# A change to a kernel

A Trainium2 kernel in Tile. Each change is traced through the code before it is run; then its result is given, and at the end why.

## The inputs

The reference program's inputs, by name, type and shape:

~~~text
L0_attn_x: float32 [16, 512, 128]
L0_attn_Wq: float32 [128, 128]
L0_attn_Wk: float32 [128, 32]
L0_attn_Wv: float32 [128, 32]
L0_attn_Wo: float32 [128, 128]
L0_ffn_Win: float32 [128, 64]
L0_ffn_bin_: float32 [64]
L0_ffn_W1: float32 [64, 16]
L0_ffn_b1: float32 [64, 16]
L0_ffn_W2: float32 [64, 16]
L0_ffn_b2: float32 [64]
L0_ffn_Wout: float32 [64, 128]
L0_ffn_bout: float32 [128]
L1_attn_W_toP: float32 [128, 64]
L1_attn_W_U: float32 [128, 64, 4]
L1_attn_W_F: float32 [128, 64]
L1_attn_W_V: float32 [64, 4]
L1_attn_W_lam: float32 [64, 64]
L1_attn_B_mat: float32 [64, 64]
L1_attn_C_mat: float32 [64, 64]
L1_attn_W_fromP: float32 [64, 128]
L1_ffn_gate_w: float32 [8, 128]
L1_ffn_w1: float32 [8, 128, 512]
L1_ffn_w2: float32 [8, 512, 128]
~~~

## The kernel

This version passes the check below. Parts that the changes do not touch are left out, as marked.

~~~python
from contextlib import ExitStack
import concourse.bass as bass
import concourse.tile as tile
from concourse import mybir
from concourse.masks import make_causal_mask, make_identity
from concourse._compat import with_exitstack
F32 = mybir.dt.float32
U32 = mybir.dt.uint32
BF16 = mybir.dt.bfloat16
F16 = mybir.dt.float16
AF = mybir.ActivationFunctionType
ALU = mybir.AluOpType
AX = mybir.AxisListType
P = 128
S = 512
NT = S // P
D = 128
M = 64
HALF = 8
HD = 8
NR = 4
NG = 4
NH = NR * NG
NQP = 10
NKP = 3
MXR = 96
E = 8
F = 512
NF = F // P
CAP = 128
GB = 8
LATE = 25
AHEAD = 5
EPS = 1e-5
NEG = -1.0e30
LOWEST = -3.0e38
# ... lines 37 to 46 left out
):
    nc = tc.nc
    B = x_in.shape[0]
    PSUM = bass.MemoryType.PSUM
    const = ctx.enter_context(tc.tile_pool(name="const", bufs=1))
    x = []
    for b in range(B):
        xt = const.tile([P, NT, D], F32, name=f"x{b}")
        x.append(xt)
    def load(b):
        nc.sync.dma_start(out=x[b], in_=x_in[b].rearrange("(c p) d -> p c d", p=P))
    load(0)
    xnd = [tc.dram_tile([S, D], F32, name=f"xnd{b}") for b in range(B)]
    ident = const.tile([P, P], F32, name="ident")
    make_identity(nc, ident)
    mhalf = const.tile([P, NT], F32, name="mhalf")
    nc.gpsimd.memset(mhalf, -0.5)
    gate_sb = const.tile([E, D], F32, name="gate_sb")
    gateT = const.tile([D, E], F32, name="gateT")
    NG2 = B // GB
    scores = [const.tile([P, NT, GB, E], F32, name=f"scores{g}") for g in range(NG2)]
    tokT = [const.tile([CAP, GB * E], F32, name=f"tokT{g}") for g in range(NG2)]
    tokI = [const.tile([CAP, GB * E], U32, name=f"tokI{g}") for g in range(NG2)]
    gainT = [const.tile([CAP, GB * E], F32, name=f"gainT{g}") for g in range(NG2)]
    with ExitStack() as ph:
        cst = ph.enter_context(tc.tile_pool(name="p1_const", bufs=1))
        small = ph.enter_context(tc.tile_pool(name="p1_small", bufs=4))
        w2p = ph.enter_context(tc.tile_pool(name="p1_w2", bufs=2))
        w1p = ph.enter_context(tc.tile_pool(name="p1_w1", bufs=1))
        vap = ph.enter_context(tc.tile_pool(name="p1_va", bufs=3))
        hp = ph.enter_context(tc.tile_pool(name="p1_h", bufs=5))
        ptp = ph.enter_context(tc.tile_pool(name="p1_pt", bufs=2))
        mm = ph.enter_context(tc.tile_pool(name="p1_mm", bufs=2, space=PSUM))
        avp = ph.enter_context(tc.tile_pool(name="p1_av", bufs=1, space=PSUM))
        kap = ph.enter_context(tc.tile_pool(name="p1_ka", bufs=1, space=PSUM))
        scp = ph.enter_context(tc.tile_pool(name="p1_sc", bufs=2, space=PSUM))
        stp = ph.enter_context(tc.tile_pool(name="p1_st", bufs=2, space=PSUM))
        qkp = ph.enter_context(tc.tile_pool(name="qk", bufs=1))
        rtp = ph.enter_context(tc.tile_pool(name="rt", bufs=1))
        center = cst.tile([D, D], F32, name="center")
        nc.vector.tensor_scalar_add(center, ident, -1.0 / D)
        win = cst.tile([D, 2, M], F32, name="win")
        binc = cst.tile([P, 1], F32, name="binc")
        kw1 = cst.tile([P, HALF], F32, name="kw1")
        kb1 = cst.tile([P, HALF], F32, name="kb1")
        kw2 = cst.tile([P, HALF], F32, name="kw2")
# ... lines 93 to 97 left out
        kb2 = cst.tile([M, 1], F32, name="kb2")
        nc.scalar.dma_start(out=kb2, in_=kb2_in.unsqueeze(1))
        wout = cst.tile([P, D], F32, name="wout")
        nc.scalar.dma_start(out=wout, in_=wout_in.unsqueeze(0).to_broadcast([2, M, D]))
        bout = cst.tile([1, D], F32, name="bout")
        nc.scalar.dma_start(out=bout, in_=bout_in.unsqueeze(0))
        nc.scalar.dma_start(out=gate_sb, in_=gate_in)
        rbias = cst.tile([P, HALF], F32, name="rbias")
        w2w = cst.tile([P, HALF, D], F32, name="w2w")
        ones = cst.tile([1, P], F32, name="ones1")
        onec = cst.tile([P, 1], F32, name="onec")
        kcr = cst.tile([1, D], F32, name="kcr")
        kcst = cst.tile([P, D], F32, name="kcst")
        KR = NR * HD
        wq = cst.tile([D, NH, HD], F32, name="wq")
        nc.sync.dma_start(out=wq, in_=wq_in.rearrange("k (h d) -> k h d", d=HD))
        wk = cst.tile([D, 2, NR, HD], F32, name="wk")
        nc.sync.dma_start(out=wk[:, 0, :, :], in_=wk_in.rearrange("k (h d) -> k h d", d=HD))
        wv = cst.tile([D, KR], F32, name="wv")
        nc.sync.dma_start(out=wv, in_=wv_in)
        wo = cst.tile([D, D], F32, name="wo")
        nc.sync.dma_start(out=wo, in_=wo_in)
        rope = cst.tile([P, 2, S], F32, name="rope")
# ... lines 121 to 124 left out
        wqr = cst.tile([D, NH, HD], F32, name="wqr")
        identb = cst.tile([P, P], BF16, name="identb")
        causal = cst.tile([P, S], BF16, name="causal")
        below = cst.tile([P, S], BF16, name="below")
        own = causal[:, S - P : S]
        QP = [qkp.tile([P, NG, S], BF16, name=f"qp{i}", tag=f"qp{i}") for i in range(NQP)]
        KP = [qkp.tile([P, NR, S], BF16, name=f"kp{i}", tag=f"kp{i}") for i in range(NKP)]
        ROWS = slice(0, MXR + 3)
        def packed(b):
            return [QP[(NR * b + r) % NQP] for r in range(NR)], KP[b % NKP]
        wlam = cst.tile([P, P], F32, name="wlam")
        nc.gpsimd.memset(wlam, 0.0)
        for a in range(2):
            rows = slice(a * M, (a + 1) * M)
            nc.sync.dma_start(out=wlam[rows, rows], in_=wlam_in)
        wf = cst.tile([D, M], F32, name="wf")
        nc.sync.dma_start(out=wf, in_=wf_in)
        lbias = cst.tile([P, 1], F32, name="lbias")
        wb = cst.tile([D, M], F32, name="wb")
        wx = cst.tile([D, D], F32, name="wx")
        wc = cst.tile([P, D], F32, name="wc")
        ph.enter_context(tc.manual_schedule(engines={
            mybir.EngineType.PE, mybir.EngineType.Activation, mybir.EngineType.DVE, mybir.EngineType.Pool}))
        def step(g):
            return g is not None and next(g, g) is not g
        def run(g):
            while step(g):
                pass
        held, kan_held = [0], [0]
        def bank(shape, dtype, name):
            while held[0] == 2:
                yield
            held[0] += 1
            return mm.tile(shape, dtype, name=name, tag="mm")
        def freed():
            held[0] -= 1
        def together(*gs):
            got, live = [None] * len(gs), list(enumerate(gs))
            while live:
                left = []
                for i, g in live:
                    try:
                        next(g)
                        left.append((i, g))
                    except StopIteration as end:
                        got[i] = end.value
                live = left
                if live:
                    yield
            return got
        def norm(xt, name="kan_xT", pool=None, whole=False):
            st = small.tile([P, NT, 6], F32, name="ln_st")
            mv = small.tile([P, NT, 2], F32, name="ln_mv")
            for c in range(NT):
                nc.vector.bn_stats(out=st[:, c, :], in_=xt[:, c, :])
            yield
            for c in range(NT):
                nc.vector.bn_aggr(out=mv[:, c, :], in_=st[:, c, :])
            rstd = small.tile([P, NT], F32, name="ln_rstd")
            nc.gpsimd.tensor_scalar_add(rstd, mv[:, :, 1], EPS)
            nc.gpsimd.tensor_tensor(rstd, rstd, mhalf, ALU.pow)
            yield
            yield
            xl = w2p.tile([P, NT, D], F32, name="kan_x")
            if whole:
                for c in range(NT):
                    nc.vector.tensor_scalar(xl[:, c, :], xt[:, c, :], mv[:, c, 0:1], rstd[:, c : c + 1],
                                            ALU.subtract, ALU.mult)
            else:
                nc.vector.tensor_mul(xl, xt, rstd.unsqueeze(2).to_broadcast([P, NT, D]))
            yield
            yield
            xT = yield from turned(xl, name, pool or w2p)
            return xl, xT
        def turned(src, name, pool):
            ps = yield from bank([P, NT, P], F32, "ps_t")
            for c in range(NT):
                nc.tensor.transpose(ps[:, c, :], src[:, c, :], ident)
            yield
            dst = pool.tile([P, S], F32, name=name)
            nc.scalar.copy(dst, ps.rearrange("p c q -> p (c q)"))
            freed()
            yield
            return dst
        def kan(b):
            _, xT = yield from norm(x[b])
            ps = yield from bank([P, S], F32, "ps_s")
            nc.tensor.matmul(ps, lhsT=win.rearrange("d a m -> d (a m)"), rhs=xT, start=True, stop=True)
            yield
            sk = w2p.tile([P, S], F32, name="kan_s")
            nc.scalar.copy(sk, ps)
            freed()
            yield
            while kan_held[0]:
                yield
            kan_held[0] = 1
            po = kap.tile([P, NT, D], F32, name="ps_ko")
            hs = []
            for t in range(HALF + 1):
                if t < HALF:
                    h = hp.tile([P, S], F32, name="kan_h")
                    nc.scalar.activation(h, sk, AF.Relu, bias=rbias[:, t : t + 1], scale=kw1[:, t : t + 1])
                    hs.append(h)
                if t == 1:
                    nc.gpsimd.tensor_tensor(x[b], x[b], kcst.unsqueeze(1).to_broadcast([P, NT, D]), ALU.add)
                if t > 0:
                    u = t - 1
                    for c in range(NT):
                        nc.tensor.matmul(po[:, c, :], lhsT=hs[u][:, bass.ts(c, P)], rhs=w2w[:, u, :],
                                         start=(u == 0 and c == 0), stop=(u == HALF - 1), skip_group_check=True)
                yield
                yield
            nc.vector.tensor_add(x[b], po, x[b])
            kan_held[0] = 0
            yield
        def parts(r, dst, copies):
            copies(dst[:, 0, :], r)
            yield
            nc.gpsimd.tensor_tensor(r, r, dst[:, 0, :], ALU.subtract)
            yield
            copies(dst[:, 1, :], r)
            yield
            nc.gpsimd.tensor_tensor(dst[:, 2, :], r, dst[:, 1, :], ALU.subtract)
            yield
        def spread(part, heads, name):
            scr = tc.dram_tile([3, HD, heads, S], BF16, name=name)
            for i in range(3):
                nc.sync.dma_start(out=scr[i].rearrange("d h t -> h d t"), in_=part[:, i, :])
            return scr
        def attn_in(b, st):
            _, xT = yield from norm(x[b])
            pk = yield from bank([2 * KR, S], F32, "ps_pk")
            nc.tensor.matmul(pk, lhsT=wk.rearrange("k w h d -> k (w h d)"), rhs=xT, start=True, stop=True)
            yield
            ka = w1p.tile([KR, S], F32, name="rope_ka")
            nc.vector.tensor_mul(ka, pk[0:KR, :], rope[0:KR, 0, :])
            kb = w1p.tile([KR, S], F32, name="rope_kb")
            nc.vector.tensor_mul(kb, pk[KR : 2 * KR, :], rope[KR : 2 * KR, 1, :])
            freed()
            pa = yield from bank([P, S], F32, "ps_pa")
            nc.tensor.matmul(pa, lhsT=wq.rearrange("k h d -> k (h d)"), rhs=xT, start=True, stop=True)
            yield
            nc.gpsimd.tensor_tensor(ka, ka, kb, ALU.add)
            ta = w1p.tile([P, S], F32, name="rope_a")
            nc.vector.tensor_mul(ta, pa, rope[:, 0, :])
            freed()
            pb = yield from bank([P, S], F32, "ps_pb")
            nc.tensor.matmul(pb, lhsT=wqr.rearrange("k h d -> k (h d)"), rhs=xT, start=True, stop=True)
            yield
            tb = w1p.tile([P, S], F32, name="rope_b")
            nc.vector.tensor_mul(tb, pb, rope[:, 1, :])
            freed()
            pv = yield from bank([P, NT, KR], F32, "ps_v")
            for c in range(NT):
                nc.tensor.matmul(pv[:, c, :], lhsT=xT[:, bass.ts(c, P)], rhs=wv, start=True, stop=True)
            yield
            nc.gpsimd.tensor_tensor(ta, ta, tb, ALU.add)
            kpart = w1p.tile([KR, 3, S], BF16, name="kpart")
            kp_steps = parts(ka, kpart, nc.gpsimd.tensor_copy)
            step(kp_steps)
            va = vap.tile([P, NT, NR, 32], F32, name="va")
            nc.gpsimd.memset(va[:, :, :, HD:32], 0.0)
            nc.gpsimd.memset(va[:, :, :, HD : HD + 1], 1.0)
            nc.vector.tensor_copy(va[:, :, :, 0:HD], pv.rearrange("p c (r d) -> p c r d", d=HD))
            freed()
            st["va"] = va
            yield
            qpart = w1p.tile([P, 3, S], BF16, name="qpart")
            qp_steps = parts(ta, qpart, nc.scalar.copy)
            while step(qp_steps):
                step(kp_steps)
                yield
            run(kp_steps)
            qp, kp = packed(b)
            ks = spread(kpart, NR, f"ks{b}")
            qs = spread(qpart, NH, f"qs{b}")
            N = 3 * HD
            for j in range(3):
                nc.sync.dma_start(
                    out=kp[j * N : (j + 1) * N, :, :],
                    in_=ks[j].rearrange("d r t -> d (r t)").unsqueeze(0).to_broadcast([3, HD, NR * S]),
                )
            for r in range(NR):
                while taken[0] < NR * b + r - NQP + 1:
                    yield
                src = qs[:, :, r * NG : (r + 1) * NG, :].rearrange("i d h t -> (i d) (h t)")
                nc.sync.dma_start(out=qp[r][0 : 3 * N, :, :],
                                  in_=src.unsqueeze(0).to_broadcast([3, N, NG * S]))
            yield
        def centered(ps, w):
            ps = ps[:, 0 : w.shape[1]]
            nc.tensor.matmul(ps, lhsT=center, rhs=w, start=True, stop=True)
            nc.vector.tensor_copy(w, ps)
        def center_win():
            psc = yield from bank([P, 2 * M], F32, "ps_kc0")
            centered(psc, win.rearrange("d a m -> d (a m)"))
            freed()
        def prepare():
            nc.vector.scalar_tensor_tensor(rbias, in0=kw1, scalar=binc, in1=kb1, op0=ALU.mult, op1=ALU.add)
            nc.gpsimd.memset(ones, 1.0)
            nc.gpsimd.memset(onec, 1.0)
            psc = yield from bank([1, D], F32, "ps_kc")
            nc.tensor.matmul(psc, lhsT=kb2, rhs=wout[0:M, :], start=True, stop=True)
            nc.vector.tensor_add(kcr, psc, bout)
            freed()
            yield
            psc = yield from bank([P, D], F32, "ps_kc2")
            nc.tensor.matmul(psc, lhsT=ones, rhs=kcr, start=True, stop=True)
            nc.vector.tensor_scalar_mul(kcst, psc, 0.5)
            freed()
            for u in range(HALF):
                nc.vector.tensor_scalar(w2w[:, u, :], wout, kw2[:, u : u + 1], 0.5, ALU.mult, ALU.mult)
                if u == HALF // 2:
                    yield
            yield
# ... lines 340 to 365 left out
        filling = [True]
        def kan_in(b):
            if b not in begun_in:
                begun_in.add(b)
                yield from kan(b)
                through.add(b)
            while b not in through:
                yield
        def forward():
            for b in range(2, B):
                if filling[0]:
                    yield from kan_in(b)
        def stage_in(b, st):
            late = b in through
            yield from kan_in(b)
            for _ in range(LATE if late else 0):
                yield
            yield from attn_in(b, st)
        BANKS = [(3, (0,)), (3, (1,)), (3, (2,)), (3, (3,)), (2, (0,)), (2, (1,)), (2, (2,)), (2, (3,)),
                 (1, (0, 1)), (1, (2, 3)), (0, (0, 1, 2, 3))]
        def in_bank(ps, gs):
            return ps.rearrange("p (u w) -> p u w", w=S // len(gs))
        def maxima(b, st):
            qp, kp = packed(b)
            for half in range(2):
                maxs = w2p.tile([P, NT, NH // 2], F32, name="maxs")
                for r in (2 * half, 2 * half + 1):
                    for c, gs in BANKS:
                        n = (c + 1) * P
                        v = in_bank(scp.tile([P, S], F32, name="ps_sc"), gs)
                        alone = len(gs) == 1
                        if not alone:
                            nc.tensor.matmul(v[:, :, n - P : n], lhsT=identb,
                                             rhs=own.unsqueeze(1).to_broadcast([P, len(gs), P]),
                                             start=True, stop=False, skip_group_check=True)
                        for u, g in enumerate(gs):
                            nc.tensor.matmul(v[:, u, 0:n], lhsT=qp[r][0 : 9 * HD, g, bass.ts(c, P)],
                                             rhs=kp[0 : 9 * HD, r, 0:n],
                                             start=alone, stop=(u == len(gs) - 1), skip_group_check=True)
                        h = (r % 2) * NG + gs[0]
                        if alone:
                            nc.vector.tensor_tensor_reduce(
                                below[:, 0:n], v[:, 0, 0:n], causal[:, S - n : S], 1.0, LOWEST,
                                ALU.add, ALU.max, accum_out=maxs[:, c, h : h + 1],
                            )
                        else:
                            nc.vector.tensor_reduce(maxs[:, c, h : h + len(gs)], v[:, :, 0:n], AX.X, ALU.max)
                        yield
                sides.append(max_rows(b, half, maxs))
        def max_rows(b, half, maxs):
            H2 = NH // 2
            ms = w2p.tile([P, NT, 3, H2], BF16, name="ms")
            r = w2p.tile([P, NT, H2], F32, name="ms_r")
            nc.vector.tensor_scalar_mul(ms[:, :, 0, :], maxs, -1.0)
            nc.vector.scalar_tensor_tensor(r, in0=maxs, scalar=-1.0, in1=ms[:, :, 0, :],
                                           op0=ALU.mult, op1=ALU.subtract)
            nc.vector.tensor_copy(ms[:, :, 1, :], r)
            nc.vector.tensor_sub(ms[:, :, 2, :], r, ms[:, :, 1, :])
            yield
            yield
            pm = yield from bank([3 * H2, NT, P], BF16, "ps_m")
            for c in range(NT):
                nc.tensor.transpose(pm[:, c, :], ms[:, c, :, :].rearrange("p i h -> p (i h)"), identb)
            yield
            mr = w2p.tile([3 * H2, S], BF16, name="mr")
            nc.vector.tensor_copy(mr, pm.rearrange("p c q -> p (c q)"))
            freed()
            scr = tc.dram_tile([3, H2, S], BF16, name=f"ms{b}_{half}")
            nc.sync.dma_start(out=scr.rearrange("i h t -> (i h) t"), in_=mr)
            for k in range(2):
                nc.sync.dma_start(out=packed(b)[0][2 * half + k][MXR : MXR + 3, :, :],
                                  in_=scr[:, k * NG : (k + 1) * NG, :])
            yield
        OFF = [0, 512, 896, 1152]
        def weights(b, st):
            qp, kp = packed(b)
            st["pt"] = {}
            for r in range(NR):
                pt = ptp.tile([P, NG, 1280], F32, name="pt")
                st["pt"][r] = pt
                for c, gs in BANKS:
                    c = NT - 1 - c
                    n = S - c * P
                    v = in_bank(stp.tile([P, S], F32, name="ps_st"), gs)
                    for u, g in enumerate(gs):
                        nc.tensor.matmul(v[:, u, 0:n], lhsT=kp[ROWS, r, bass.ts(c, P)],
                                         rhs=qp[r][ROWS, g, c * P : S], start=True, stop=True)
                    o = pt[:, gs[0] : gs[0] + len(gs), OFF[c] : OFF[c] + n]
                    nc.scalar.activation(o, v[:, :, 0:n], AF.Exp, scale=HD ** -0.5)
                    dg = o[:, :, 0:P]
                    nc.gpsimd.affine_select(out=dg, in_=dg, compare_op=ALU.is_ge, fill=0.0, base=0,
                                            pattern=[[0, len(gs)], [1, P]], channel_multiplier=-1)
                    if c == NT - 1:
                        taken[0] = NR * b + r + 1
                    yield
        def outputs(b, st, r):
            pt, va, y = st["pt"].pop(r), st["va"], st["y"]
            for _ in range(4):
                yield
            po = avp.tile([P, S], F32, name="ps_av")
            for c in range(NT):
                n = S - c * P
                for g in range(NG):
                    nc.tensor.matmul(po[32 * g : 32 * g + 32, c * P : S], lhsT=va[:, c, r, :],
                                     rhs=pt[:, g, OFF[c] : OFF[c] + n], start=(c == 0), stop=(c == NT - 1))
                if c in (0, NT - 1):
                    yield
            oT = w2p.tile([P, NT, P], F32, name="oT")
            nc.scalar.copy(oT.rearrange("p c q -> p (c q)"), po)
            yield
            pq = yield from bank([P, NT, NG, 32], F32, "ps_oq")
            for c in range(NT):
                nc.tensor.transpose(pq[:, c, :, :].rearrange("p r w -> p (r w)"), oT[:, c, :], ident)
            yield
            rd = small.tile([P, NT, NG, 1], F32, name="rden")
            nc.vector.reciprocal(rd, pq[:, :, :, HD : HD + 1])
            nc.vector.tensor_mul(y[:, :, r, :, :], pq[:, :, :, 0:HD], rd.to_broadcast([P, NT, NG, HD]))
            freed()
            st["out"].append(r)
            yield
        def stage_out(b, st):
            yT = yield from turned(st["y"].rearrange("p c r g d -> p c (r g d)"), "yT", w1p)
            po = yield from bank([P, NT, D], F32, "ps_o")
            for c in range(NT):
                nc.tensor.matmul(po[:, c, :], lhsT=yT[:, bass.ts(c, P)], rhs=wo, start=True, stop=True)
            yield
            nc.vector.tensor_add(x[b], po, x[b])
            freed()
            yield
            yield from kan(b)
            yield from gated(0, b)
        scored = [0, 0]
        routed = set()
        done = [0]
        hurry = [False]
        def gated(k, b):
            xn, xT = yield from norm(x[b], whole=True)
            nc.sync.dma_start(out=xnd[b].rearrange("(c p) d -> p c d", p=P), in_=xn)
            ps = yield from bank([P, NT, E], F32, "ps_g")
            for c in range(NT):
                nc.tensor.matmul(ps[:, c, :], lhsT=xT[:, bass.ts(c, P)], rhs=gateT, start=True, stop=True)
            yield
            nc.vector.tensor_copy(scores[b // GB][:, :, b % GB, :], ps)
            freed()
            scored[k] += 1
            yield
        def routing(k, g):
            while scored[k] < (g + 1) * GB:
                yield
            N = GB * E
            sc3 = scores[g].rearrange("p c b e -> p (c b) e")
            mx = rtp.tile([P, NT * GB], F32, name="mx")
            probs = rtp.tile([P, NT, N], F32, name="probs")
# ... lines 519 to 526 left out
            sm = rtp.tile([P, NT * GB], F32, name="sm")
# ... lines 528 to 536 left out
            wk = rtp.tile([N, S], F32, name="wk")
            nc.vector.tensor_copy(wk, ps.rearrange("n c q -> n (c q)"))
            freed()
            gain = rtp.tile([N, CAP], F32, name="gain")
            tok = rtp.tile([N, CAP], U32, name="tok")
            for i in range(CAP // 8):
                m8 = gain[:, bass.ts(i, 8)]
                for op in range(3):
                    if op == 0:
                        nc.vector.max(out=m8, in_=wk)
                    elif op == 1:
                        nc.vector.max_index(tok[:, bass.ts(i, 8)], m8, wk)
                    else:
                        nc.vector.match_replace(out=wk, in_to_replace=m8, in_values=wk, imm_value=-1.0)
                    yield
                    if not hurry[0]:
                        yield
                        yield
                        yield
            tokf = rtp.tile([N, CAP], F32, name="tokf")
# ... lines 557 to 567 left out
            yield
        final = [(NR * (B - 1) + r) % NQP for r in range(NR)]
        mw1, mw2, xgs, xins = [], [], [], []
        def expert_weights():
            homes = [f"qp{i}" for i in range(NQP) if i not in final]
            homes += [f"kp{i}" for i in range(NKP) if i != (B - 1) % NKP]
            for e in range(0, E, 2):
                w1 = qkp.tile([D, 2, F], F32, name=f"mw1_{e}", tag=homes[e])
                w2 = qkp.tile([P, 2, NF, D], F32, name=f"mw2_{e}", tag=homes[e + 1])
                for i in range(2):
                    nc.sync.dma_start(out=w1[:, i, :], in_=mw1_in[e + i])
                    nc.sync.dma_start(out=w2[:, i, :, :], in_=mw2_in[e + i].rearrange("(c p) d -> p c d", p=P))
                    mw1.append(w1[:, i, :])
                    mw2.append(w2[:, i, :, :])
        order = [(k, b, e) for k in range(2) for b in range(B) for e in range(E)]
        begun, fetched, moved = [0], [0], [0]
        def fetch():
            for i, (k, b, e) in enumerate(order):
                g, n = b // GB, (b % GB) * E + e
                while (k, g) not in routed or i >= moved[0] + 2 * E or taken[0] < NR * (B - 1) + min(i // E, 1) + 1:
                    yield
                if i in (0, E):
                    xgs.append(qkp.tile([CAP, E, D], F32, name=f"xg{i}", tag=f"qp{final[i // E]}"))
                nc.gpsimd.indirect_dma_start(
                    out=xgs[i // E % 2][:, e, :], out_offset=None, in_=xnd[b],
                    in_offset=bass.IndirectOffsetOnAxis(ap=tokI[g][:, n : n + 1], axis=0),
                )
                fetched[0] += 1
                yield
        def dispatch():
            while taken[0] < NR * B:
                yield
            for i, (k, b, e) in enumerate(order):
                while i >= fetched[0] or i > begun[0] + AHEAD:
                    yield
                if i in (0, E):
                    xins.append(qkp.tile([D, E, CAP], F32, name=f"xin{i}", tag=f"qp{final[2 + i // E]}"))
# ... lines 605 to 611 left out
        def experts():
            mo = ptp.tile([P, 10, S], F32, name="mo", tag="pt")
            hs = [mo[:, i, :].rearrange("p (f j) -> p f j", f=NF) for i in range(4)]
            rest = [mo[:, 4, bass.ts(i, D)] for i in range(4)]
            def half(i, dtype):
                return mo[:, i // 2, i % 2 * (S // 2) : (i % 2 + 1) * (S // 2)].bitcast(dtype)
            sels = [half(14 + i, BF16) for i in range(4)]
# ... lines 619 to 625 left out
            while begun[0] < len(order) or any(line):
                now = None
                if begun[0] < moved[0]:
# ... lines 629 to 632 left out
                    pst = scp.tile([P, NF, CAP], F32, name="ps_h", tag="ps_sc")
# ... lines 634 to 641 left out
                if line[1]:
# ... lines 643 to 645 left out
                    py = stp.tile([CAP, D], F32, name="ps_y", tag="ps_st")
# ... lines 647 to 657 left out
                if line[3]:
                    k, b, e, u = line[3]
                    if e == 0:
                        acc = avp.tile([P, NT, D], F32, name="acc", tag="ps_av")
# ... lines 662 to 674 left out
        def folded():
            tmp = w2p.tile([P, 2, M, 4], F32, name="wu", tag="kan_s")
# ... lines 677 to 680 left out
            tm2 = w2p.tile([P, S], F32, name="wtmp", tag="oT")
# ... lines 682 to 715 left out
        def recurrence(pair):
            half = [slice(a * M, (a + 1) * M) for a in range(2)]
            rows = (2 * pair, 2 * pair + 1)
            xTs = yield from together(*(norm(x[b], f"rope_{'ab'[a]}", w1p, True) for a, b in enumerate(rows)))
            xTs = [xT for _, xT in xTs]
            pf = yield from bank([P, S], F32, "ps_f")
            for a in range(2):
                nc.tensor.matmul(pf[half[a], :], lhsT=wf, rhs=xTs[a], start=True, stop=True)
            yield
            fg = w2p.tile([P, S], F32, name="fg", tag="kan_s")
            nc.scalar.activation(fg, pf, AF.Tanh, scale=0.5)
            freed()
            yield
            pl = yield from bank([P, S], F32, "ps_l")
            nc.tensor.matmul(pl, lhsT=wlam, rhs=fg, start=True, stop=True)
            yield
            lam = w2p.tile([P, S], F32, name="lam", tag="oT")
            nc.scalar.activation(lam, pl, AF.Tanh, bias=lbias, scale=0.25)
            freed()
            yield
            nc.vector.tensor_scalar(lam, lam, 0.5, 0.5, ALU.mult, ALU.add)
            pu = yield from bank([P, S], F32, "ps_u")
            for a in range(2):
                nc.tensor.matmul(pu[half[a], :], lhsT=wb, rhs=xTs[a], start=True, stop=True)
            yield
            s = w2p.tile([P, S], F32, name="s", tag="y")
            nc.vector.tensor_tensor_scan(s, lam, pu, 0.0, ALU.mult, ALU.add)
            freed()
            yield
            def leave(a, b):
                po = yield from bank([P, NT, D], F32, "ps_h2")
                for c in range(NT):
                    nc.tensor.matmul(po[:, c, :], lhsT=xTs[a][:, bass.ts(c, P)], rhs=wx, start=True, stop=False)
                    nc.tensor.matmul(po[:, c, :], lhsT=s[half[a], bass.ts(c, P)], rhs=wc[half[a], :],
                                     start=False, stop=True)
                    if c == 1:
                        yield
                yield
                nc.vector.tensor_add(x[b], po, x[b])
                freed()
                yield
                yield from gated(1, b)
            yield from together(*(leave(a, b) for a, b in enumerate(rows)))
        def recurrences():
            while scored[0] < B:
                yield
            for pair in range(B // 2):
                while done[0] < 2 * pair + 2:
                    yield
                yield from recurrence(pair)
        taken = [0]
        sts = [dict() for _ in range(B)]
        sides = []
        TURNS = NR * len(BANKS)
        def turn():
            sides[:] = [g for g in sides if step(g)]
        def finish(*gs):
            while any(g in sides for g in gs):
                turn()
        run(center_win())
        first = stage_in(0, sts[0])
        for _ in range(8):
            step(first)
        sides.append(prepare())
        sides.append(first)
        for _ in range(12):
            turn()
        second = stage_in(1, sts[1])
        sides.append(second)
        sides.append(forward())
        finish(first, second)
        into = second
        for b in range(-1, B):
            if b == 2:
                sides.append(folded())
                sides.extend(routing(k, g) for k in range(2) for g in range(NG2))
            if b == B - 1:
                expert_weights()
                sides.append(fetch())
            filling[0] = b < 0
            wts = weights(b, sts[b]) if b >= 0 else None
            mxs = maxima(b + 1, sts[b + 1]) if b + 1 < B else None
            if b >= 0:
                sts[b]["y"] = w2p.tile([P, NT, NR, NG, HD], F32, name="y")
                sts[b]["out"] = []
            for i in range(TURNS):
                step(wts)
                step(mxs)
                if b >= 0 and i and i % len(BANKS) == 0:
                    sides.append(outputs(b, sts[b], i // len(BANKS) - 1))
                if b > 0 and i == 13:
                    sides.append(stage_out(b - 1, sts[b - 1]))
                if b + 3 < B and i == TURNS - 12:
                    ahead = stage_in(b + 3, sts[b + 3])
                    sides.append(ahead)
                turn()
            step(mxs)
            if b >= 0:
                sides.append(outputs(b, sts[b], NR - 1))
            if b + 2 < B:
                finish(into)
                into = ahead
        hurry[0] = True
        while len(sts[B - 1]["out"]) < NR:
            turn()
        sides.append(stage_out(B - 1, sts[B - 1]))
        sides.append(recurrences())
        main = experts()
        while step(main):
            turn()
_INS = [
# ... lines 827 to 833 left out
_OUTS = [((16, 512, 128), "float32")]
def _constants():
    import numpy as np
    f = np.float32
    half = HD // 2
    inv = (f(1.0) / np.power(f(10000.0), np.arange(half, dtype=f) / f(half))).astype(f)
    fr = (np.arange(S, dtype=f)[None, :] * inv[:, None]).astype(f)
    cos, sin = np.cos(fr).astype(f), np.sin(fr).astype(f)
    d = np.arange(P) % HD
    rope = np.stack([cos[d % half], np.where((d < half)[:, None], -sin[d % half], sin[d % half])], axis=1)
    w = np.arange(P) % 32
    rows = np.stack(
# ... lines 846 to 848 left out
def kernel(**inputs):
# ... lines 850 to 853 left out
    from concourse.bass_utils import run_bass_kernel_spmd as _run
    nc = _bacc.Bacc("TRN2", target_bir_lowering=False, num_devices=1)
    given = {name: _np.ascontiguousarray(inputs[name]) for name in _INS}
    given.update(_constants())
    arrays, args = {}, []
    for name, a in given.items():
        arrays[f"in_{name}_dram"] = a
        args.append(nc.dram_tensor(f"in_{name}_dram", a.shape, _mybir.dt.from_np(a.dtype), kind="ExternalInput").ap())
    for i, (shape, dtype) in enumerate(_OUTS):
        dt = _mybir.dt.from_np(_np.dtype(dtype))
        args.append(nc.dram_tensor(f"out_{i}_dram", shape, dt, kind="ExternalOutput").ap())
# ... lines 865 to 870 left out
~~~

## The check

Each version is built for the chip and then run in the instruction-level simulator with its race detector on. The run must end, and the outputs must be finite and agree with the reference within bounds. A version can fail by a data race, a semaphore race, a deadlock, NaN or inf, wrong values, a read of memory that it has not written, or a refusal by the build. The simulator fills memory that was never written with NaN and refuses most reads of bytes that still belong to an earlier tile. Tile gives a tile its slot at its first write; tiles of one tag take their slots in the order in which the code first writes them, while other ready work may be reordered; a deadlock over slots is found when the kernel is built.

## Change 1, to the kernel above

~~~diff
--- before.py
+++ after.py
@@ -150,6 +150,17 @@
         def run(g):
             while step(g):
                 pass
+        RATE = {"pe": 1.0, "dve": 0.65, "act": 0.75, "pool": 1.0}
+        MOST = {"pe": 1.5, "dve": 1.0, "act": 1.2, "pool": 1.5}
+        room, paced = dict(MOST), [False]
+        def need(**work):
+            while paced[0] and any(room[e] + 0.25 < min(w, MOST[e]) for e, w in work.items()):
+                yield
+            for e, w in work.items():
+                room[e] -= w
+        def refill():
+            for e in room:
+                room[e] = min(room[e] + RATE[e], MOST[e])
         held, kan_held = [0], [0]
         def bank(shape, dtype, name):
             while held[0] == 2:
@@ -175,9 +186,11 @@
         def norm(xt, name="kan_xT", pool=None, whole=False):
             st = small.tile([P, NT, 6], F32, name="ln_st")
             mv = small.tile([P, NT, 2], F32, name="ln_mv")
+            yield from need(dve=1.1)
             for c in range(NT):
                 nc.vector.bn_stats(out=st[:, c, :], in_=xt[:, c, :])
             yield
+            yield from need(dve=0.6, pool=1.4)
             for c in range(NT):
                 nc.vector.bn_aggr(out=mv[:, c, :], in_=st[:, c, :])
             rstd = small.tile([P, NT], F32, name="ln_rstd")
@@ -185,12 +198,16 @@
             nc.gpsimd.tensor_tensor(rstd, rstd, mhalf, ALU.pow)
             yield
             yield
+            yield
             xl = w2p.tile([P, NT, D], F32, name="kan_x")
             if whole:
                 for c in range(NT):
+                    if c % 2 == 0:
+                        yield from need(dve=0.85)
                     nc.vector.tensor_scalar(xl[:, c, :], xt[:, c, :], mv[:, c, 0:1], rstd[:, c : c + 1],
                                             ALU.subtract, ALU.mult)
             else:
+                yield from need(dve=0.8)
                 nc.vector.tensor_mul(xl, xt, rstd.unsqueeze(2).to_broadcast([P, NT, D]))
             yield
             yield
@@ -198,10 +215,12 @@
             return xl, xT
         def turned(src, name, pool):
             ps = yield from bank([P, NT, P], F32, "ps_t")
+            yield from need(pe=0.55)
             for c in range(NT):
                 nc.tensor.transpose(ps[:, c, :], src[:, c, :], ident)
             yield
             dst = pool.tile([P, S], F32, name=name)
+            yield from need(act=0.6)
             nc.scalar.copy(dst, ps.rearrange("p c q -> p (c q)"))
             freed()
             yield
@@ -209,9 +228,11 @@
         def kan(b):
             _, xT = yield from norm(x[b])
             ps = yield from bank([P, S], F32, "ps_s")
+            yield from need(pe=0.9)
             nc.tensor.matmul(ps, lhsT=win.rearrange("d a m -> d (a m)"), rhs=xT, start=True, stop=True)
             yield
             sk = w2p.tile([P, S], F32, name="kan_s")
+            yield from need(act=0.6)
             nc.scalar.copy(sk, ps)
             freed()
             yield
@@ -221,6 +242,12 @@
             po = kap.tile([P, NT, D], F32, name="ps_ko")
             hs = []
             for t in range(HALF + 1):
+                work = {"act": 0.8} if t < HALF else {}
+                if t > 0:
+                    work["pe"] = 0.9
+                if t == 1:
+                    work["pool"] = 1.25
+                yield from need(**work)
                 if t < HALF:
                     h = hp.tile([P, S], F32, name="kan_h")
                     nc.scalar.activation(h, sk, AF.Relu, bias=rbias[:, t : t + 1], scale=kw1[:, t : t + 1])
@@ -234,16 +261,21 @@
                                          start=(u == 0 and c == 0), stop=(u == HALF - 1), skip_group_check=True)
                 yield
                 yield
+            yield from need(dve=0.7)
             nc.vector.tensor_add(x[b], po, x[b])
             kan_held[0] = 0
             yield
-        def parts(r, dst, copies):
+        def parts(r, dst, copies, **work):
+            yield from need(**work)
             copies(dst[:, 0, :], r)
             yield
+            yield from need(pool=1.15)
             nc.gpsimd.tensor_tensor(r, r, dst[:, 0, :], ALU.subtract)
             yield
+            yield from need(**work)
             copies(dst[:, 1, :], r)
             yield
+            yield from need(pool=1.3)
             nc.gpsimd.tensor_tensor(dst[:, 2, :], r, dst[:, 1, :], ALU.subtract)
             yield
         def spread(part, heads, name):
@@ -254,34 +286,45 @@
         def attn_in(b, st):
             _, xT = yield from norm(x[b])
             pk = yield from bank([2 * KR, S], F32, "ps_pk")
+            yield from need(pe=0.9)
             nc.tensor.matmul(pk, lhsT=wk.rearrange("k w h d -> k (w h d)"), rhs=xT, start=True, stop=True)
             yield
             ka = w1p.tile([KR, S], F32, name="rope_ka")
+            yield from need(dve=0.7)
             nc.vector.tensor_mul(ka, pk[0:KR, :], rope[0:KR, 0, :])
             kb = w1p.tile([KR, S], F32, name="rope_kb")
+            yield from need(dve=0.7)
             nc.vector.tensor_mul(kb, pk[KR : 2 * KR, :], rope[KR : 2 * KR, 1, :])
             freed()
             pa = yield from bank([P, S], F32, "ps_pa")
+            yield from need(pe=0.9)
             nc.tensor.matmul(pa, lhsT=wq.rearrange("k h d -> k (h d)"), rhs=xT, start=True, stop=True)
             yield
+            yield from need(pool=1.25)
             nc.gpsimd.tensor_tensor(ka, ka, kb, ALU.add)
             ta = w1p.tile([P, S], F32, name="rope_a")
+            yield from need(dve=0.7)
             nc.vector.tensor_mul(ta, pa, rope[:, 0, :])
             freed()
             pb = yield from bank([P, S], F32, "ps_pb")
+            yield from need(pe=0.9)
             nc.tensor.matmul(pb, lhsT=wqr.rearrange("k h d -> k (h d)"), rhs=xT, start=True, stop=True)
             yield
             tb = w1p.tile([P, S], F32, name="rope_b")
+            yield from need(dve=0.7)
             nc.vector.tensor_mul(tb, pb, rope[:, 1, :])
             freed()
             pv = yield from bank([P, NT, KR], F32, "ps_v")
+            yield from need(pe=0.9)
             for c in range(NT):
                 nc.tensor.matmul(pv[:, c, :], lhsT=xT[:, bass.ts(c, P)], rhs=wv, start=True, stop=True)
             yield
+            yield from need(pool=1.25)
             nc.gpsimd.tensor_tensor(ta, ta, tb, ALU.add)
             kpart = w1p.tile([KR, 3, S], BF16, name="kpart")
-            kp_steps = parts(ka, kpart, nc.gpsimd.tensor_copy)
+            kp_steps = parts(ka, kpart, nc.gpsimd.tensor_copy, pool=0.6)
             step(kp_steps)
+            yield from need(dve=0.3, pool=0.55)
             va = vap.tile([P, NT, NR, 32], F32, name="va")
             nc.gpsimd.memset(va[:, :, :, HD:32], 0.0)
             nc.gpsimd.memset(va[:, :, :, HD : HD + 1], 1.0)
@@ -290,11 +333,8 @@
             st["va"] = va
             yield
             qpart = w1p.tile([P, 3, S], BF16, name="qpart")
-            qp_steps = parts(ta, qpart, nc.scalar.copy)
-            while step(qp_steps):
-                step(kp_steps)
-                yield
-            run(kp_steps)
+            qp_steps = parts(ta, qpart, nc.scalar.copy, act=0.6)
+            yield from together(kp_steps, qp_steps)
             qp, kp = packed(b)
             ks = spread(kpart, NR, f"ks{b}")
             qs = spread(qpart, NH, f"qs{b}")
@@ -411,23 +451,28 @@
                         else:
                             nc.vector.tensor_reduce(maxs[:, c, h : h + len(gs)], v[:, :, 0:n], AX.X, ALU.max)
                         yield
-                sides.append(max_rows(b, half, maxs))
+                urgent.append(max_rows(b, half, maxs))
         def max_rows(b, half, maxs):
             H2 = NH // 2
+            yield from need(dve=0.45)
             ms = w2p.tile([P, NT, 3, H2], BF16, name="ms")
             r = w2p.tile([P, NT, H2], F32, name="ms_r")
             nc.vector.tensor_scalar_mul(ms[:, :, 0, :], maxs, -1.0)
             nc.vector.scalar_tensor_tensor(r, in0=maxs, scalar=-1.0, in1=ms[:, :, 0, :],
                                            op0=ALU.mult, op1=ALU.subtract)
+            yield
+            yield from need(dve=0.45)
             nc.vector.tensor_copy(ms[:, :, 1, :], r)
             nc.vector.tensor_sub(ms[:, :, 2, :], r, ms[:, :, 1, :])
             yield
             yield
             pm = yield from bank([3 * H2, NT, P], BF16, "ps_m")
+            yield from need(pe=0.3)
             for c in range(NT):
                 nc.tensor.transpose(pm[:, c, :], ms[:, c, :, :].rearrange("p i h -> p (i h)"), identb)
             yield
             mr = w2p.tile([3 * H2, S], BF16, name="mr")
+            yield from need(dve=0.4)
             nc.vector.tensor_copy(mr, pm.rearrange("p c q -> p (c q)"))
             freed()
             scr = tc.dram_tile([3, H2, S], BF16, name=f"ms{b}_{half}")
@@ -464,6 +509,8 @@
                 yield
             po = avp.tile([P, S], F32, name="ps_av")
             for c in range(NT):
+                if c < 2:
+                    yield from need(pe=1.0 if c == 0 else 1.4)
                 n = S - c * P
                 for g in range(NG):
                     nc.tensor.matmul(po[32 * g : 32 * g + 32, c * P : S], lhsT=va[:, c, r, :],
@@ -471,13 +518,16 @@
                 if c in (0, NT - 1):
                     yield
             oT = w2p.tile([P, NT, P], F32, name="oT")
+            yield from need(act=0.6)
             nc.scalar.copy(oT.rearrange("p c q -> p (c q)"), po)
             yield
             pq = yield from bank([P, NT, NG, 32], F32, "ps_oq")
+            yield from need(pe=0.5)
             for c in range(NT):
                 nc.tensor.transpose(pq[:, c, :, :].rearrange("p r w -> p (r w)"), oT[:, c, :], ident)
             yield
             rd = small.tile([P, NT, NG, 1], F32, name="rden")
+            yield from need(dve=0.55)
             nc.vector.reciprocal(rd, pq[:, :, :, HD : HD + 1])
             nc.vector.tensor_mul(y[:, :, r, :, :], pq[:, :, :, 0:HD], rd.to_broadcast([P, NT, NG, HD]))
             freed()
@@ -486,9 +536,11 @@
         def stage_out(b, st):
             yT = yield from turned(st["y"].rearrange("p c r g d -> p c (r g d)"), "yT", w1p)
             po = yield from bank([P, NT, D], F32, "ps_o")
+            yield from need(pe=0.9)
             for c in range(NT):
                 nc.tensor.matmul(po[:, c, :], lhsT=yT[:, bass.ts(c, P)], rhs=wo, start=True, stop=True)
             yield
+            yield from need(dve=0.7)
             nc.vector.tensor_add(x[b], po, x[b])
             freed()
             yield
@@ -502,9 +554,11 @@
             xn, xT = yield from norm(x[b], whole=True)
             nc.sync.dma_start(out=xnd[b].rearrange("(c p) d -> p c d", p=P), in_=xn)
             ps = yield from bank([P, NT, E], F32, "ps_g")
+            yield from need(pe=0.9)
             for c in range(NT):
                 nc.tensor.matmul(ps[:, c, :], lhsT=xT[:, bass.ts(c, P)], rhs=gateT, start=True, stop=True)
             yield
+            yield from need(dve=0.2)
             nc.vector.tensor_copy(scores[b // GB][:, :, b % GB, :], ps)
             freed()
             scored[k] += 1
@@ -542,6 +596,7 @@
             for i in range(CAP // 8):
                 m8 = gain[:, bass.ts(i, 8)]
                 for op in range(3):
+                    yield from need(dve=0.75)
                     if op == 0:
                         nc.vector.max(out=m8, in_=wk)
                     elif op == 1:
@@ -765,13 +820,18 @@
                 yield from recurrence(pair)
         taken = [0]
         sts = [dict() for _ in range(B)]
+        urgent = []
         sides = []
         TURNS = NR * len(BANKS)
         def turn():
+            urgent[:] = [g for g in urgent if step(g)]
             sides[:] = [g for g in sides if step(g)]
+            refill()
         def finish(*gs):
+            pace, paced[0] = paced[0], False
             while any(g in sides for g in gs):
                 turn()
+            paced[0] = pace
         run(center_win())
         first = stage_in(0, sts[0])
         for _ in range(8):
@@ -792,7 +852,7 @@
             if b == B - 1:
                 expert_weights()
                 sides.append(fetch())
-            filling[0] = b < 0
+            filling[0], paced[0] = b < 0, b >= 0
             wts = weights(b, sts[b]) if b >= 0 else None
             mxs = maxima(b + 1, sts[b + 1]) if b + 1 < B else None
             if b >= 0:
@@ -802,20 +862,20 @@
                 step(wts)
                 step(mxs)
                 if b >= 0 and i and i % len(BANKS) == 0:
-                    sides.append(outputs(b, sts[b], i // len(BANKS) - 1))
+                    urgent.append(outputs(b, sts[b], i // len(BANKS) - 1))
                 if b > 0 and i == 13:
                     sides.append(stage_out(b - 1, sts[b - 1]))
-                if b + 3 < B and i == TURNS - 12:
+                if b + 3 < B and i == TURNS - 17:
                     ahead = stage_in(b + 3, sts[b + 3])
                     sides.append(ahead)
                 turn()
             step(mxs)
             if b >= 0:
-                sides.append(outputs(b, sts[b], NR - 1))
+                urgent.append(outputs(b, sts[b], NR - 1))
             if b + 2 < B:
                 finish(into)
                 into = ahead
-        hurry[0] = True
+        hurry[0], paced[0] = True, False
         while len(sts[B - 1]["out"]) < NR:
             turn()
         sides.append(stage_out(B - 1, sts[B - 1]))
~~~

### Trace

**Step 1. The hunks in order.**
- `RATE`, `MOST`, `room`, `need`, `refill`: Python bookkeeping, no instruction.
- `norm`: needs for DVE and Pool, one more yield before `kan_x`.
- `turned`, `kan`: needs between getting a `mm` bank and using it, and before each of nine kan trips.
- `parts`: needs. `attn_in`: needs, and `together(kp_steps, qp_steps)` replaces the paired loop.
- `maxima`: `max_rows` goes to `urgent`. `max_rows`: needs and one yield.
- `outputs`, `stage_out`, `gated`, `routing`: needs.
- `turn` steps `urgent` first, then `sides`, then refills. `finish` turns pacing off for its length.
- Main loop: `paced` on for b >= 0, `outputs` urgent, `stage_in(b+3)` at i=27 instead of 32, pacing off after the loop.

No tile shape, tag or operand changes. Only emission order changes, under `manual_schedule`.

**Step 2. Can `need` loop for ever?** The test is `room[e] + 0.25 < min(w, MOST[e])`. `w` is capped at `MOST`, and `refill` raises room towards `MOST` each turn. DVE 1.1 counts as 1.0, granted at room 0.75, leaving -0.35, then 0.3 next turn. `run(center_win())` calls no `need`. After the last b, `paced[0]` is False. Unpaced work still deducts, so a debt is possible: a kan costs PE about 0.9 per two turns against 1.0 per turn, and attention spends about 10 Pool units over some 20 turns. The rates cover that. No endless loop, given that competing generators finish.

**Step 3. Does `together` preserve `parts`?** `step(kp_steps)` may return inside its first `need` with nothing emitted. The later `together` resumes it there. Both generators end before `spread` reads `kpart` and `qpart`. Within each, copy, subtract, copy, subtract stay in order, and the reads of `ta` and `ka` follow the adds already emitted. Complete at `yield from together(kp_steps, qp_steps)`.

**Step 4. Is `pt` (two slots) rewritten too early?** `outputs(b, r)` is appended at i=11(r+1). Its four yields fill i..i+3, and c=0 comes at i+4 if `need(pe=1.0)` passes; PE room after one refill is at least 0.75, and 0.75+0.25 reaches 1.0. Then comes need 1.4. With room 0 after c=0, refill gives 1.0 and 1.25 fails. A kan trip may take 0.9, leaving 0.1, then 1.1, and 1.35 fails. Kan has a second yield, so room then reaches 1.5 and the need passes. That is c=1..3 near i+7 or i+8. `pt` r+2 is first written at i+11. Other PE users could stretch this by a turn or so. The order holds with margin.

**Step 5. Is `y` complete before `stage_out` reads it?** This is an order by turn count, with no test in the code: `if b > 0 and i == 13`. `outputs(b-1, 3)` is first stepped at i=0 or earlier in `finish`. Unpaced it would write `y` at i=8: four yields, c=0 at 4, the rest at 5, copy at 6, transposes at 7, multiply at 8. Slack is five turns. The PE 1.4 need adds about two. ACT 0.6 passes after any refill (-0.25+0.75+0.25=0.75). PE 0.5 passes too. DVE 0.55 costs one or two turns at most: the floor is 0.3+0.25. The bank wait is the open term, since sides hold a bank over `need(dve=0.7)` twice. `urgent` runs first, so a bank freed in the previous turn is usually taken there, though another side can take it later in the same turn it is freed. `stage_out` itself must pass `bank` and `need(pe=0.55)`. The likely total is i=10 to 12, so the write precedes the read. A bad mix would make row group 3 of `y` a read of an old tile. Not closed for every mix.

**Step 6. Are the maxima rows in time?** Half 0 enters `urgent` at i=22 and half 1 after i=43. The first is read at i=0 of the next loop, the second at i=22. About 22 turns cover six yields and small needs. The second `ms` group reads `r`, written before the new yield. Safe.

**Step 7. Does `stage_in(b+3)`, five turns earlier, overwrite `kp` too soon?** `KP[(b+3)%3]` is `KP[b%3]`, read by `weights(b)` until i=43. With `late`, 25 yields from i=27 put `attn_in` at about turn 52. Without it, a whole kan (norm about 9, projection 2, loop 18) comes first, then attention. Could a kan already begun by `forward` shorten it? `filling` is false from b=0, so its last kan ends well before its batch is asked for. The write to `kp` is past 44 either way. QP is guarded by `while taken[0] < ...`.

**Step 8. `va`, three slots.** `va(b+3)` is written after turn 52 plus norm and four projections; `outputs(b, 3)` reads `va(b)` by about i=8 of the next loop, turn 52. Order kept.

**Step 9. Three live `kan_s` or `kan_x` on two slots?** A third `kan_s` would block ACT before the first's last Relu. Stage_out's kan loop runs near i=33 to 51. Stage_in's kan copies `sk` near 40, waits on `kan_held`, then runs to about turn 70, i=26 of the next loop. The next stage_out's `sk` comes near i=33. So at most two. For `kan_x`, the attention norm (i 26..35), stage_out's kan norm (22..31) and the next stage_in norm (27..36) lie close. Each holds `kan_x` only from the DVE write to the transposes, two yields plus a bank. Three at once could come from a first waiter whose bank is held by a DVE read emitted later. Possible in principle, and the earlier start brings the three closer; not established.

**Step 10. Banks.** Every holder calls `freed()` without asking for another bank meanwhile, so a paced holder cannot cycle in the Python. `avp` is safe: the copy to `oT` needs one turn after the last matmul, and the next `outputs` is 11 turns behind. `kap` stays under `kan_held`, released after the add is emitted.

**Step 11. Hidden parts.** The left-out lines of `routing`, `experts` and `dispatch` run with pacing off at the end; only `need(dve=0.75)` per op enters routing, in front of ops on its own single-slot tiles. Their deciding lines are not printed.

**Step 12. Weighing.** No certain fault was found. The riskiest access is `stage_out`'s transposes of `y` at i=13. What holds it is `urgent[:] = [...]` being stepped first, together with the bounded needs of step 5. Next is a slot deadlock over `kan_x`, from step 9. The forecast is that the version passes, with a residual risk of a slot cycle found at build.

Verdict before the run: it passes the check (chance of passing: 64 in 100).

### Result

The version deadlocked.

~~~text
DeadlockException: Deadlock detected!
Tile mw1_6_12224 (needed by I-12226, InstDMACopy from kernel.py::633) is waiting for a slot of tag 'kp1' of pool 'qk' (bufs=1); all of that tag's slots are held by kp1_217.
Tile mw1_0_12206 (needed by I-12208, InstDMACopy from kernel.py::633) is waiting for a slot of tag 'qp4' of pool 'qk' (bufs=1); all of that tag's slots are held by qp4_210.
Tile mw2_0_12207 (needed by I-12209, InstDMACopy from kernel.py::634) is waiting for a slot of tag 'qp5' of pool 'qk' (bufs=1); all of that tag's slots are held by qp5_211.
Tile mw1_2_12212 (needed by I-12214, InstDMACopy from kernel.py::633) is waiting for a slot of tag 'qp6' of pool 'qk' (bufs=1); all of that tag's slots are held by qp6_212.
Tile mw2_6_12225 (needed by I-12227, InstDMACopy from kernel.py::634) is waiting for a slot of tag 'kp2' of pool 'qk' (bufs=1); all of that tag's slots are held by kp2_218.
Tile mw2_2_12213 (needed by I-12215, InstDMACopy from kernel.py::634) is waiting for a slot of tag 'qp7' of pool 'qk' (bufs=1); all of that tag's slots are held by qp7_213.
Tile mw1_4_12218 (needed by I-12220, InstDMACopy from kernel.py::633) is waiting for a slot of tag 'qp8' of pool 'qk' (bufs=1); all of that tag's slots are held by qp8_214.
Tile mw2_4_12219 (needed by I-12221, InstDMACopy from kernel.py::634) is waiting for a slot of tag 'qp9' of pool 'qk' (bufs=1); all of that tag's slots are held by qp9_215.
Tile kan_s_3551 (needed by I-3552, InstTensorCopy from kernel.py::236) is waiting for a slot of tag 'kan_s' (without tag= or offset=, a tile's tag is its name) of pool 'p1_w2' (bufs=2); all of that tag's slots are held by kan_s_3052, kan_s_3428.
If the tiles on a line above must be live at the same time, raise bufs= for their tag or give some of them another tag.
  line 925, in kernel: with _tile.TileContext(nc) as tc:
~~~

## Trying a fix

The message says that the copy at line 236, `nc.scalar.copy(sk, ps)`, is waiting to write `kan_s_3551` while `kan_s_3052` and `kan_s_3428` hold both slots. Step 9 counted at most two live. `kan` copies `sk` first and only then waits at `while kan_held[0]`, so `kan_held` orders the Relu loops but not the copies. Change 1's `yield from need(**work)` in those loops, with `stage_in(b + 3)` at `TURNS - 17`, lets the queue grow to three. The third copy then precedes the first kan's last Relu in ACT's order, which alone frees `kan_s_3052`. The `mw1`/`mw2` lines only follow. A repair can admit at most two kans until their last Relu. Admission before `norm` leaves a waiting kan holding no bank, `kan_x` or `kan_xT`.

~~~diff
--- before.py
+++ after.py
@@ -162,5 +162,5 @@
             for e in room:
                 room[e] = min(room[e] + RATE[e], MOST[e])
-        held, kan_held = [0], [0]
+        held, kan_held, kan_open = [0], [0], [0]
         def bank(shape, dtype, name):
             while held[0] == 2:
@@ -227,4 +227,7 @@
             return dst
         def kan(b):
+            while kan_open[0] == 2:
+                yield
+            kan_open[0] += 1
             _, xT = yield from norm(x[b])
             ps = yield from bank([P, S], F32, "ps_s")
@@ -253,4 +256,6 @@
                     nc.scalar.activation(h, sk, AF.Relu, bias=rbias[:, t : t + 1], scale=kw1[:, t : t + 1])
                     hs.append(h)
+                    if t == HALF - 1:
+                        kan_open[0] -= 1
                 if t == 1:
                     nc.gpsimd.tensor_tensor(x[b], x[b], kcst.unsqueeze(1).to_broadcast([P, NT, D]), ALU.add)
~~~

A third kan starts only once an earlier one has emitted its last Relu, so its later copy finds that slot's release ahead of it in ACT's order. An admitted kan needs nothing from a waiting one, and `finish` still drains. Waiting shifts later norms and the prologue's third kan, so a `kan_x` or `kan_xT` cycle, or the turn-counted `y` of step 5, may show. `folded` borrows the same tag and stays unguarded. A pass is more likely than not. Chance of passing: 72 in 100.

The patched version passed the check.

The run confirms that admitting two kans until their last Relu removes the slot cycle that the build reported; the patched version was not run on a chip. The two runs do not separate the share of the new needs from that of the earlier `stage_in(b + 3)`. The patch cures the fault among kans. It gives up some overlap, since a third kan's `norm` and projection wait too, though only its copy needs the slot. The tile `wu` in `folded` takes the same tag without the count and could be mended next. The line that gives `wu` this tag is printed; the lines that write and read it are left out, so its safety rests on the run alone. The tile `fg` in `recurrence` takes the tag too, but `while scored[0] < B` lets it start only after every kan is over.

## Why change 1 failed

A tile takes its slot at its first write, and `manual_schedule` keeps Activation in emission order, by the check's rules and the code. Before the change no `need` stood in the loop: nine trips of two yields took a fixed 18 turns, so two kans fitted in `TURNS = 44`. That spacing by turns, with no count in the code, protected the copies. With `need` in front of each trip, a refusal lengthens the loop.

On a chip. The build stops while the instructions are being ordered, so no program exists and nothing reaches a chip.

The trace in hindsight. Step 9 named the right mechanism, "A third `kan_s` would block ACT before the first's last Relu", then closed it with "So at most two". Its turns, 33 to 51 and up to about 70, use 18 turns or so per kan, as if the new `need(**work)` never refused. Steps 4 and 5 had already charged such waits to `outputs`. Where a batch runs two kans, their 36 fixed turns leave 8 of 44 for 18 paced trips, and the two yields after each `need` let no delay be recovered. Lateness can then carry from batch to batch. The patched version counts open kans and so does not rest on these turns.

Step 2 weighed the kan's PE cost alone against the refill, although `urgent` and earlier `sides` draw on the same `room` first. "The rates cover that" rules out an endless wait, not a late one.

Step 4 took room 0 after c=0; its own floor of 0.75 gives -0.25. Step 12 left a slot cycle only over `kan_x`. Step 6 counts six yields in `max_rows`; the changed code has five, which leaves its finding as it is. Step 11 puts the left-out lines of `routing` at the end with pacing off. The generators join `sides` at `b == 2`, and `routing(0, 0)` goes on once eight batches are scored, which falls inside the main loop with pacing on. The floors in steps 4 and 5 (PE room "at least 0.75", ACT "after any refill") also hold only while pacing is on, since `finish` turns it off and `need` then deducts without a test.

To carry over. When a change adds waits inside a loop that holds slots on a manually ordered queue, recount the loop's length with those waits and with lateness carried over several batches. Compare it with the period at which new holders of the tag emit their first write, or look for a count in the code that bounds the holders whatever the timing.
